# A change to a kernel

A Trainium2 kernel in raw Bass. Each change is traced through the code before it is run; then its result is given, and at the end why.

## The inputs

The reference program's inputs, by name, type and shape:

~~~text
x: float32 [8, 256, 512]
cond_2048: float32 [8, 512]
L0_cond_Wq: float32 [256, 256]
L0_cond_Wk: float32 [256, 256]
L0_cond_Wv: float32 [256, 256]
L0_cond_b: float32 [1]
L0_ffn_gate_W_packed: int32 [4096, 256]
L0_ffn_gate_scales: float32 [4096, 16]
L0_ffn_up_W_packed: int32 [4096, 256]
L0_ffn_up_scales: float32 [4096, 16]
L0_ffn_down_W_packed: int32 [512, 2048]
L0_ffn_down_scales: float32 [512, 128]
~~~

## The kernel

This version passes the check below. Parts that the changes do not touch are left out, as marked.

~~~python
from contextlib import ExitStack
import concourse.bass as bass
import numpy as np
from concourse import mybir
P = 128
B, C, T = 8, 256, 512
F = 4096
NHEAD, DH = 16, 16
CK = C // P
TT = T // P
BLOCK = 32
QUADS = NHEAD // 4
UNIT_HEADS = P // DH
HALF = 64
SLOTS = NHEAD // 2
SEED_ROW = 48
MAX_ROW = 51
STACK_ROWS = 53
SEED_Q = 1024.0
MASK_K = 32768.0
MAX_K = 16.0
SCORE_SCALE = DH ** -0.5
Y_SCALE = 64.0
W_SCALE = 64.0
I_SCALE = 64.0
CODE_SCALE = 2.0 ** 14
UNITS = F // P
GROUP = 4
CHUNKS = B * C // 512
STEPS = CHUNKS * UNITS
RING = 2 * GROUP
IN_RING = GROUP + 1
AHEAD_UNITS = 3
LAST_CHUNK = (CHUNKS - 1) * UNITS
LAST_SHARED = LAST_CHUNK // GROUP - 1
SOLO = 2
WORDS = 2 * P + 2 * P + 256
DQ_STEPS = 5
STACK_DMAS = 10
MAX_DMAS = 4
def build(nc, x, mask, bias, wq, wk, wv, packed, scales, out):
    f32, f16, u32 = mybir.dt.float32, mybir.dt.float16, mybir.dt.uint32
    ALU, ACT, AX = mybir.AluOpType, mybir.ActivationFunctionType, mybir.AxisListType
    ctx = ExitStack()
    with ctx:
        def sb(name, shape, dt):
            return ctx.enter_context(nc.sbuf_tensor(name, shape, dt))
        def ps(name, shape, dt):
            return ctx.enter_context(nc.psum_tensor(name, shape, dt))
        def sem(name):
            return ctx.enter_context(nc.semaphore(name))
        y_hi = sb("y_hi", [P, TT, 4 * C], f16)
        y_lo = sb("y_lo", [P, TT, 4 * C], f16)
        w_ring = sb("w_ring", [P, RING, 2, 2, WORDS], f16)
# ... lines 55 to 59 left out
        w_dram = nc.dram_tensor("w_parts", [UNITS, P, 2, 2, WORDS], f16, kind="Internal").ap()
        big = sb("big", [P, 8192], f32)
# ... lines 62 to 76 left out
        gelu = sb("gelu", [P, 2, T], f32)
        inter = sb("inter", [P, T], f32)
# ... lines 79 to 84 left out
        any_key = sb("any_key", [P, B], f32)
        any_now = sb("any_now", [P, 1], f32)
        in_hi = sb("in_hi", [P, IN_RING, T], f16)
        in_lo = sb("in_lo", [P, IN_RING, T], f16)
        x_parts = [sb("x_hi", [P, 2, T], f16), sb("x_lo", [P, 2, T], f16)]
        w_proj = [big[:, 6400 + i * 512:6400 + (i + 1) * 512].rearrange("p (k o) -> p k o", k=CK) for i in range(3)]
        mask_all = big[:, 0:B * T]
        mask_b = big[0:B, 4096:4608]
        mask_s = big[0:B, 4608:5120]
        any_b = big[0:B, 5120:5121]
        bias_b = big[0:B, 5121:5122]
        bias_s = big[0:B, 5122:5123]
        bias_hi = big[0:B, 5124:5125].bitcast(f16)[:, 0:1]
        bias_lo = big[0:B, 5125:5126]
        seed = big[0:B, 5632:5632 + 768].bitcast(f16).rearrange("b (r t) -> b r t", r=3)
        seed_dram = nc.dram_tensor("seed_rows", [B, 3, T], f16, kind="Internal").ap()
        qk_dram = nc.dram_tensor("qk_parts", [2, 4, DH, UNIT_HEADS, T], f16, kind="Internal").ap()
        psum = ps("psum", [P, 8, 512], f32)
        p_score, p_max, p_av, p_misc = psum[:, 0:4, :], psum[:, 4:6, :], psum[:, 6, :], psum[:, 7, :]
        def gate_bank(u):
            return psum[:, 0 if u > LAST_CHUNK and u % 2 else 2, :]
        def up_bank(u):
            return psum[:, 1 if u > LAST_CHUNK and u % 2 else 3, :]
        def out_bank(j, r):
            return psum[:, 2 + r % 2 if j < LAST_SHARED else 4 + r, :]
        proj_in = [sem(f"proj_in{i}") for i in range(3)]
        ident_in = sem("ident_in")
        mask_in = sem("mask_in")
        masks_in = sem("masks_in")
        seed_in = sem("seed_in")
        setup = sem("setup")
        fixed = sem("fixed")
        dve_own = sem("dve_own")
        any_set = sem("any_set")
        seed_out = sem("seed_out")
# ... lines 120 to 145 left out
        y_lo_s = sem("y_lo_s")
# ... lines 147 to 151 left out
        acc_in = sem("acc_in")
        w_out = [sem(f"w_out{i}") for i in range(RING)]
        w_in = [sem(f"w_in{i}") for i in range(RING)]
        gate_mm = sem("gate_mm")
        up_mm = sem("up_mm")
        gelu_s = sem("gelu_s")
        inter_s = sem("inter_s")
        in_hi_s = sem("in_hi_s")
        in_lo_s = sem("in_lo_s")
        sum_mm = sem("sum_mm")
        acc_add = sem("acc_add")
# ... lines 163 to 165 left out
        block = ctx.enter_context(nc.Block())
        AHEAD = 10
        PLAN = (
            "F1 A2 m A3 m AO m S00 S01 V1a m m S10 V1b V1h m S11 m Y S20 MT MH XH YN m m ML S21 MV A0 m m A1 m "
            "S30 m S31 m Q0a m Q0b m Q0h Q0l",
            "X A2 m S00 m d0 K0a K0b m K0h S01 m S10 m A3 K0l AO m m S11 Y m MT MH ML S20 MV m S21 m Q1a YN m Q1b "
            "Q1h m S30 Q1l A0 m m A1 m S31 m",
            "S00 K1a m S01 m K1b K1h m S10 m F0 K1l S11 m A2 m d1 A3 MT AO m MH m S20 ML Y m S21 MV m V0a YN m "
            "S30 m S31 A0 m m A1 m m",
            "S00 m S01 d2 m A2 m m V0b S10 V0h m m A3 m AO S11 m MT m S20 m Y YN MH m ML U G1 S21 MV m S30 A0 m S31 m "
            "A1 m wh m wl",
        )
        SHARED_PLAN = (
            "S00 m m A2 | V1a | S01 m m A3 | V1b | V1h AO S10 m m | | S11 m m | MT Y MH XH ML YN | S20 m m A0 | MV | "
# ... lines 180 to 187 left out
        WORK = ("Q0", "K0", "Q1", "K1", "V0", "V1")
# ... lines 189 to 212 left out
        def attention():
            for b in range(B):
                yield b, 0, "any", None
                for g in range(QUADS):
                    for step, arg in plan(g, b == 0, b == B - 1, b >= SOLO):
                        yield b, g, step, arg
            for step in "| A2 | A3 | AO | | Y | YN".split():
                yield B, 0, step, None
        def ffn(c):
            for u in range(UNITS * c, UNITS * (c + 1)):
                for step in ("G0", "G1", "G2", "G3", "U0", "U1", "U2", "U3"):
                    yield u, step, None
                if u >= GROUP and u % GROUP == 0:
                    for r in range(4):
                        for i in range(GROUP):
                            yield u, "D", (u // GROUP - 1, r, i)
            if c == CHUNKS - 1:
                for step in ("G0", "G1"):
                    yield STEPS, step, None
                for r in range(4):
                    for i in range(GROUP):
                        yield STEPS, "D", (STEPS // GROUP - 1, r, i)
        def schedule():
            steps = list(attention())
            ready = [n + 1 for n, (b, g, step, _) in enumerate(steps) if step == "YN" and g == 0 and b >= 2 and b % 2 == 0]
            for b, g, step, arg in steps[:ready[0]]:
                yield "attention", b, g, step, arg
            for c in range(CHUNKS):
                rest = list(ffn(c))
                span = steps[ready[c]:ready[c + 1]] if c < CHUNKS - 1 else []
                left = sum(step == "|" for _, _, step, _ in span)
                for b, g, step, arg in span:
                    yield "attention", b, g, step, arg
                    if step == "|":
                        count = len(rest) // left
                        left -= 1
                        for u, name, part in rest[:count]:
                            yield "ffn", u, None, name, part
                        rest = rest[count:]
                for u, name, part in rest:
                    yield "ffn", u, None, name, part
        def wait_from(eng, sem, value):
            if not isinstance(value, int) or value > 0:
                eng.wait_ge(sem, value)
        def wait_apart(eng, spare, sem, value):
            eng.wait_ge(sem, value)
            eng.reg_mov(spare, 0)
        def group_free(eng, n):
            wait_from(eng, sum_mm, 4 * (n // GROUP - 1))
        def pair(value):
            return float(np.array([value, value], np.float16).view(np.float32)[0])
        def load_x(sp, b):
            sp.dma_start(x_in, x[b].rearrange("(k p) t -> p k t", p=P)).then_inc(x_loaded, 16)
        def load_unit(sp, n):
            wait_from(sp, w_f_s, n - 1)
            sp.dma_start(dq_packed[:, n % 2], packed[n]).then_inc(dq_in[n % 2], 16)
            sp.dma_start(dq_scales[:, n % 2],
                         scales[n].unsqueeze(1).broadcast_to([8, 16, WORDS])).then_inc(dq_in[n % 2], 16)
        def spill_unit(sp, n):
            sp.wait_ge(w_lo_s, n + 1)
            sp.dma_start(w_dram[n], w_ring[:, n % RING]).then_inc(w_out[n % RING], 16)
        def reload_unit(sp, n):
            group_free(sp, n)
            if n < UNITS + RING:
                sp.wait_ge(w_out[n % RING], 16 * (UNITS // RING))
            sp.dma_start(w_ring[:, n % RING], w_dram[n % UNITS]).then_inc(w_in[n % RING], 16)
        def store_rows(sp, c):
            for r in range(4):
                sp.wait_ge(acc_add, 4 * ((c + 1) * UNITS // GROUP - 1) + r + 1)
                sp.dma_start(out[(4 * c + r) * P:(4 * c + r + 1) * P, :], acc[:, r, :]).then_inc(stored, 16)
        def load_rows(sp, c):
            wait_from(sp, stored, 64 * c)
            sp.dma_start(acc[:, :, :], x.rearrange("b (k p) t -> p (b k) t", p=P)[:, 4 * c:4 * c + 4, :]).then_inc(acc_in, 16)
        def store_qk(sp, b, u, side):
            sp.wait_ge(qk_lo, 4 * b + 2 * u + side + 1)
            for n in (2 * side, 2 * side + 1):
                sp.dma_start(qk_dram[u, n].rearrange("r h q -> h r q"), parts[:, u, n]).then_inc(qk_out[u], 16)
        def fill_stack(sp, b, side, u, again):
            sp.wait_ge(qk_out[u], 64 * b + 64)
            if again:
                sp.wait_ge(score_mm, 32 * (b - 2) + 16 * u + 16)
            slots = slice(4 * u, 4 * u + 4)
            for e in range(2):
                r, heads = HALF * e, slice(4 * e, 4 * e + 4)
                sp.dma_start(q_stack[r:r + 32, side, slots, :],
                             qk_dram[u, 0:1, :, heads].broadcast_to([2, DH, 4, T])).then_inc(stack_in[u], 16)
                sp.dma_start(q_stack[r + 32:r + 48, side, slots, :], qk_dram[u, 1, :, heads]).then_inc(stack_in[u], 16)
                sp.dma_start(k_stack[r:r + 32, side, slots, :], qk_dram[u, 2:4, :, heads]).then_inc(stack_in[u], 16)
                sp.dma_start(k_stack[r + 32:r + 48, side, slots, :], qk_dram[u, 2, :, heads]).then_inc(stack_in[u], 16)
                sp.dma_start(k_stack[r + SEED_ROW:r + SEED_ROW + 3, side, slots, :],
                             seed_dram[b].unsqueeze(1).broadcast_to([3, 4, T])).then_inc(stack_in[u], 16)
# ... lines 304 to 310 left out
        def weight_f(pool, n):
            pool.wait_ge(dq_step, DQ_STEPS * n + DQ_STEPS)
            wait_from(pool, w_lo_s, n)
            nc.gpsimd.tensor_tensor(dq_w[:, :, :], dq_code[:, :, :].bitcast(f16),
                                    dq_scales[:, n % 2].unsqueeze(1).broadcast_to([P, 2, WORDS]),
                                    ALU.mult).then_inc(w_f_s, 1)
        def weight_hi(act, n):
            if n >= RING:
                group_free(act, n)
                act.wait_ge(w_out[n % RING], 16 * (n // RING))
            act.wait_ge(w_f_s, n + 1)
            nc.scalar.activation(w_ring[:, n % RING, 0], dq_w[:, :, :], ACT.Copy,
                                 scale=CODE_SCALE * W_SCALE).then_inc(w_hi_s, 1)
        def weight_lo(dve, n):
            dve.wait_ge(w_hi_s, n + 1)
            nc.vector.scalar_tensor_tensor(out=w_ring[:, n % RING, 1], in0=dq_w[:, :, :], scalar=CODE_SCALE * W_SCALE,
                                           in1=w_ring[:, n % RING, 0], op0=ALU.mult,
                                           op1=ALU.subtract).then_inc(w_lo_s, 1)
        def decode(dve, n, k):
            done, raw = DQ_STEPS * n, dq_packed[:, n % 2]
            if k == 0:
                dve.wait_ge(dq_in[n % 2], 32 * (n // 2) + 32)
                wait_from(dve, w_f_s, n)
            if k < 2:
                nc.vector.tensor_scalar(dq_code[:, k], raw, 9 - 4 * k, 0x0E000E00, ALU.logical_shift_left,
                                        ALU.bitwise_and).then_inc(dq_step, 1)
                nc.vector.tensor_scalar(dq_sign[:, k], raw, 12 - 4 * k, 0x80008000, ALU.logical_shift_left,
                                        ALU.bitwise_and).then_inc(dq_step, 1)
            else:
                dve.wait_ge(dq_step, done + 4)
                nc.vector.tensor_tensor(dq_code[:, :, :], dq_sign[:, :, :], dq_code[:, :, :],
                                        ALU.bitwise_or).then_inc(dq_step, 1)
        @block.sync
        def _(sp):
            load_x(sp, 0)
            for i, w in enumerate((wq, wk, wv)):
                sp.dma_start(w_proj[i], w.rearrange("(k p) o -> p k o", p=P)).then_inc(proj_in[i], 16)
            load_unit(sp, 0)
            load_unit(sp, 1)
            sp.wait_ge(setup, 4)
            sp.wait_ge(fixed, 2)
            sp.dma_start(seed_dram, seed).then_inc(seed_out, 16)
            store_qk(sp, 0, 0, 0)
            store_qk(sp, 0, 0, 1)
            sp.wait_ge(x_lo_s, 1)
            sp.wait_ge(v_proj, 1)
            load_x(sp, 1)
            sp.wait_ge(seed_out, 16)
            fill_stack(sp, 0, 0, 0, False)
            move_max(sp, 0, 0, 0)
            load_rows(sp, 0)
            for kind, b, g, step, arg in schedule():
                if kind == "ffn":
                    u, c = b, b // UNITS
                    if step == "G0" and u < STEPS:
                        if u + AHEAD_UNITS + 1 < UNITS:
                            load_unit(sp, u + AHEAD_UNITS + 1)
                        if UNITS <= u + GROUP - 1 < STEPS:
                            reload_unit(sp, u + GROUP - 1)
                    elif step == "U2" and u + AHEAD_UNITS - 1 < UNITS:
                        for n in range(0 if u == 0 else u + AHEAD_UNITS - 1, u + AHEAD_UNITS):
                            spill_unit(sp, n)
                    elif step == "U0" and c and u % UNITS == 1:
                        store_rows(sp, c - 1)
                    elif step == "G2" and c and u % UNITS == 2:
                        load_rows(sp, c)
                elif step == "X":
                    if b + 2 < B:
# ... lines 379 to 385 left out
                    fill_stack(sp, b, b % 2, 1, False)
                elif step == "G1":
                    fill_stack(sp, b + 1, 1 - b % 2, 1, b > 0)
                elif step == "U" and b < SOLO:
                    load_unit(sp, b + 2)
            store_rows(sp, CHUNKS - 1)
            sp.wait_ge(stored, 64 * CHUNKS)
        @block.gpsimd
        def _(pool):
            for e in range(2):
                nc.gpsimd.memset(k_stack[HALF * e + 32:HALF * e + 64].bitcast(f32), pair(MAX_K)).then_inc(fixed, 1)
                pool.wait_ge(fixed, e + 1)
            nc.gpsimd.memset(v_rows[:, :, :, :], 0.0).then_inc(fixed, 1)
            pool.wait_ge(fixed, 3)
# ... lines 400 to 405 left out
            def split_y(b, g):
                q = 4 * b + g
                hi, lo = (y[:, :, b % 4 * C + g // 2 * P:b % 4 * C + g // 2 * P + P].rearrange(
                    "p t (e l c) -> p t e l c", e=2, l=2)[:, :, :, g % 2, :] for y in (y_hi, y_lo))
                f = y_f[:, :, :].rearrange("p t (e c) -> p t e c", e=2)
                if b >= 4:
                    pool.wait_ge(up_mm, UNITS * (b // 2 - 1))
                wait_apart(pool, pool_spare, y_norm, q + 1)
                nc.gpsimd.tensor_copy(hi, f).then_inc(y_hi_s, 1)
                wait_apart(pool, pool_spare, y_hi_s, q + 1)
                nc.gpsimd.tensor_tensor(lo, f, hi, ALU.subtract).then_inc(y_lo_s, 1)
            def x_low(b):
                pool.wait_ge(x_hi_s, b + 1)
                nc.gpsimd.tensor_tensor(x_parts[1][:, :, :], x_in, x_parts[0][:, :, :],
                                        ALU.subtract).then_inc(x_lo_s, 1)
            x_low(0)
            weight_f(pool, 0)
            def inter_low(u):
                wait_apart(pool, pool_spare, in_hi_s, u + 1)
                nc.gpsimd.tensor_tensor(in_lo[:, u % IN_RING, :], inter[:, :], in_hi[:, u % IN_RING, :],
                                        ALU.subtract).then_inc(in_lo_s, 1)
            for kind, b, g, step, arg in schedule():
                if kind == "ffn":
# ... lines 429 to 434 left out
                    split_y(*((b, g - 1) if g else (b - 1, 3)))
                elif step == "XH":
                    x_low(b + 1)
                elif step == "d2" and b < SOLO:
                    weight_f(pool, b + 1)
        @block.scalar
        def _(act):
            def qk_part(b, side, u, first, bank):
                n = 4 * b + 2 * u + side
                if not first:
                    act.wait_ge(qk_out[u], 64 * b)
                    if side == 0 and u == 0:
                        act.wait_ge(any_set, b + 1)
                act.wait_ge(qk_proj, n + 1)
                scale = (1.0 if first else 1.0 / W_SCALE) if side else any_now[:, :]
                nc.scalar.activation(qk[side][u][0], bank, ACT.Copy, scale=scale).then_inc(qk_hi, 1)
# ... lines 451 to 457 left out
            def x_high(b):
                act.wait_ge(x_loaded, 16 * b + 16)
                wait_from(act, v_proj, 2 * b)
                nc.scalar.copy(x_parts[0][:, :, :], x_in).then_inc(x_hi_s, 1)
            def max_part(b, g, first):
                q = 4 * b + g
                act.wait_ge(max_t, q + 1)
                if not (first and g == 0):
                    act.wait_ge(max_in, 16 * MAX_DMAS * q)
                nc.scalar.activation(max_rows[0][:, :], p_misc[0:16, 0:P], ACT.Copy,
                                     scale=-1.0 / MAX_K).then_inc(max_hi_s, 1)
            act.dma_start(mask_all[:, 0:T], mask[0].partition_broadcast(P)).then_inc(mask_in, 16)
            act.dma_start(mask_b, mask).then_inc(seed_in, 16)
            act.dma_start(bias_b, bias.partition_broadcast(B)).then_inc(seed_in, 16)
            act.dma_start(mask_all[:, T:],
                          mask[1:].rearrange("b t -> (b t)").partition_broadcast(P)).then_inc(masks_in, 16)
            act.wait_ge(any_set, 1)
            for u in range(2):
                for side in range(2):
# ... lines 477 to 480 left out
            for i in range(3):
                act.wait_ge(proj_in[i], 16)
                nc.scalar.activation(w_parts[i][0], w_proj[i], ACT.Copy, scale=W_SCALE).then_inc(wp_hi_s, 1)
            store_qk(act, 0, 1, 0)
            store_qk(act, 0, 1, 1)
            weight_hi(act, 0)
            max_part(0, 0, True)
            def copy_av(q):
                act.wait_ge(av_done, 4 * q + 4)
                wait_from(act, y_t, q)
                nc.scalar.copy(av_sb[:, :], p_av).then_inc(av_out, 1)
            def gelu_part(u):
                act.wait_ge(gate_mm, u + 1)
                wait_from(act, inter_s, u - 1)
                nc.scalar.activation(gelu[:, u % 2, :], gate_bank(u), ACT.Gelu_apprx_tanh,
                                     scale=1.0 / (Y_SCALE * W_SCALE)).then_inc(gelu_s, 1)
            def inter_high(u):
                act.wait_ge(inter_s, u + 1)
                if u >= IN_RING:
                    act.wait_ge(sum_mm, 4 * ((u - IN_RING) // GROUP + 1))
                nc.scalar.copy(in_hi[:, u % IN_RING, :], inter[:, :]).then_inc(in_hi_s, 1)
            for kind, b, g, step, arg in schedule():
                if kind == "ffn":
                    u = b
                    if step == "G0" and u:
                        inter_high(u - 1)
                    elif step == "G1" and SOLO < u + AHEAD_UNITS - 1 < UNITS:
                        weight_hi(act, u + AHEAD_UNITS - 1)
                    elif step == "G3":
                        gelu_part(u)
# ... lines 511 to 531 left out
                        qk_part(b + 1, "QK".index(step[0]), u, False, p_misc)
                elif step == "XH":
                    x_high(b + 1)
                elif step == "wh" and b < SOLO:
                    weight_hi(act, b + 1)
        @block.vector
        def _(dve):
            for e in range(2):
                nc.vector.memset(q_stack[HALF * e + 32:HALF * e + 64].bitcast(f32), pair(SEED_Q)).then_inc(setup, 1)
            dve.wait_ge(mask_in, 16)
            nc.vector.reduce_max(any_now[:, :], mask_all[:, 0:T], AX.X).then_inc(any_set, 1)
            dve.wait_ge(seed_in, 32)
            nc.vector.reduce_max(any_b, mask_b, AX.X).then_inc(dve_own, 1)
            nc.vector.tensor_scalar(mask_s, mask_b, 1.0, MASK_K, ALU.subtract, ALU.mult).then_inc(dve_own, 1)
            nc.vector.tensor_scalar(bias_s, bias_b, 1.0 / (SCORE_SCALE * SEED_Q), None, ALU.mult).then_inc(dve_own, 1)
            dve.wait_ge(dve_own, 3)
            nc.vector.tensor_scalar(seed[:, 0, :], mask_s, any_b, None, ALU.mult).then_inc(dve_own, 1)
            nc.vector.tensor_scalar(bias_s, bias_s, any_b, None, ALU.mult).then_inc(dve_own, 1)
            dve.wait_ge(dve_own, 5)
            nc.vector.tensor_copy(bias_hi, bias_s).then_inc(dve_own, 1)
# ... lines 552 to 557 left out
            def qk_part(b, side, u, bank, first):
                n = 4 * b + 2 * u + side
                dve.wait_ge(qk_hi, n + 1)
                scale = (1.0 if first else 1.0 / W_SCALE) if side else any_now[:, :]
                nc.vector.scalar_tensor_tensor(out=qk[side][u][1], in0=bank, scalar=scale, in1=qk[side][u][0],
                                               op0=ALU.mult, op1=ALU.subtract).then_inc(qk_lo, 1)
            def reduce_maximum(b, g, n):
                q = 4 * b + g
                if n == 0:
                    wait_from(dve, max_t, q - 1)
                dve.wait_ge(max_mm, 16 * q + n + 1)
                column = 8 * (n % 2) + n // 2
                nc.vector.reduce_max(maxima[:, g % 2, column:column + 1], p_max[:, n % 2, :], AX.X).then_inc(max_red, 1)
# ... lines 571 to 576 left out
            def max_part(b, g):
                q = 4 * b + g
                dve.wait_ge(max_hi_s, q + 1)
                nc.vector.scalar_tensor_tensor(out=max_rows[1][:, :], in0=p_misc[0:16, 0:P], scalar=-1.0 / MAX_K,
                                               in1=max_rows[0][:, :], op0=ALU.mult,
                                               op1=ALU.subtract).then_inc(max_lo_s, 1)
            def normalise(q):
# ... lines 584 to 587 left out
                nc.vector.tensor_tensor(y_f[:, :, :].rearrange("p k (h d) -> p k h d", h=4), y_rows[:, :, :, 0:DH],
                                        y_rec[:, :, :].unsqueeze(3).broadcast_to([P, TT, 4, DH]),
                                        ALU.mult).then_inc(y_norm, 1)
            y_rows = p_av.rearrange("p (k h d) -> p k h d", k=TT, h=4)
            for side, u in ((0, 0), (1, 0), (0, 1), (1, 1)):
                qk_part(0, side, u, psum[:, 2 * u + side, :], True)
            dve.wait_ge(masks_in, 16)
            nc.vector.reduce_max(any_key[:, :], mask_all.rearrange("p (b t) -> p b t", b=B),
                                 AX.X).then_inc(dve_own, 1)
            for i in range(3):
                dve.wait_ge(wp_hi_s, i + 1)
                nc.vector.scalar_tensor_tensor(out=w_parts[i][1], in0=w_proj[i], scalar=W_SCALE, in1=w_parts[i][0],
                                               op0=ALU.mult, op1=ALU.subtract).then_inc(wp_lo_s, 1)
            dve.wait_ge(dve_own, 9)
            nc.vector.tensor_scalar(any_key[:, :], any_key[:, :], 1.0 / W_SCALE, None, ALU.mult).then_inc(dve_own, 1)
            dve.wait_ge(dve_own, 10)
            for k in range(3):
                decode(dve, 0, k)
            for n in range(8):
                reduce_maximum(0, 0, n)
            weight_lo(dve, 0)
            for n in range(8, 16):
                reduce_maximum(0, 0, n)
            max_part(0, 0)
            for n in range(AHEAD):
                reduce_maximum(0, 1, n)
            def inter_part(u):
                dve.wait_ge(gelu_s, u + 1)
                dve.wait_ge(up_mm, u + 1)
                wait_from(dve, in_lo_s, u)
                nc.vector.scalar_tensor_tensor(out=inter[:, :], in0=up_bank(u),
                                               scalar=I_SCALE / (Y_SCALE * W_SCALE),
                                               in1=gelu[:, u % 2, :], op0=ALU.mult, op1=ALU.mult).then_inc(inter_s, 1)
            def add_rows(j, r):
                dve.wait_ge(sum_mm, 4 * j + r + 1)
                if j % (UNITS // GROUP) == 0:
                    dve.wait_ge(acc_in, 16 * (j // (UNITS // GROUP)) + 16)
                else:
                    dve.wait_ge(acc_add, 4 * (j - 1) + r + 1)
                nc.vector.scalar_tensor_tensor(out=acc[:, r, :], in0=out_bank(j, r), scalar=1.0 / (I_SCALE * W_SCALE),
                                               in1=acc[:, r, :], op0=ALU.mult, op1=ALU.add).then_inc(acc_add, 1)
            for kind, b, g, step, arg in schedule():
                if kind == "ffn":
                    u, n = b, b + AHEAD_UNITS
                    if step[0] == "G" and step[1] in "012" and n < UNITS:
                        decode(dve, n, int(step[1]))
                    elif step == "G3" and SOLO < n - 1 < UNITS:
                        weight_lo(dve, n - 1)
                    elif step == "U3":
                        inter_part(u)
# ... lines 638 to 651 left out
                elif step[0:2] in WORK and step[2] == "l":
                    qk_part(b + 1, "QK".index(step[0]), int(step[1]), p_misc, False)
                elif step[0] == "d" and b < SOLO:
                    decode(dve, b + 1, int(step[1]))
                elif step == "wl" and b < SOLO:
                    weight_lo(dve, b + 1)
        @block.tensor
        def _(pe):
            def first_qk(side, u, bank):
# ... lines 661 to 732 left out
            for n in range(16):
                max_tile(0, 0, 0, n, 0)
            pe.wait_ge(v_ready, 1)
            pe.wait_ge(ident_in, 2)
            transpose_maxima(0, 0)
            for n in range(AHEAD):
                max_tile(0, 0, 1, n, 0)
            def three_products(dst, u, cols, k):
                w, c = w_ring[:, u % RING], u // UNITS % 2
                cols = slice(cols + k // 2 * P, cols + k // 2 * P + P)
                hi, lo = (y[:, k, 512 * c:512 * c + 512] for y in (y_hi, y_lo))
                nc.tensor.matmul(dst, w[:, 0, k % 2, cols], hi, start=(k == 0), stop=False)
                nc.tensor.matmul(dst, w[:, 0, k % 2, cols], lo, start=False, stop=False)
                return nc.tensor.matmul(dst, w[:, 1, k % 2, cols], hi, start=False, stop=(k == TT - 1))
            def wait_bank(u, used, freed):
                if u > LAST_CHUNK:
                    wait_from(pe, freed, u - 1)
                elif u > GROUP and u % GROUP == 1:
                    pe.wait_ge(acc_add, 4 * (u // GROUP - 1) + used + 3)
                else:
                    wait_from(pe, freed, u)
            def gate(u, k):
                if k == 0:
                    if u % UNITS == 0:
                        pe.wait_ge(y_lo_s, 8 * (u // UNITS) + 8)
                    if u < UNITS:
                        pe.wait_ge(w_lo_s, u + 1)
                    else:
                        pe.wait_ge(w_in[u % RING], 16 * (u // RING - UNITS // RING) + 16)
                    wait_bank(u, 0, gelu_s)
                last = three_products(gate_bank(u), u, 0, k)
                if k == TT - 1:
                    last.then_inc(gate_mm, 1)
            def up(u, k):
                if k == 0:
                    wait_bank(u, 1, inter_s)
                last = three_products(up_bank(u), u, 2 * P, k)
                if k == TT - 1:
                    last.then_inc(up_mm, 1)
            def down(j, r, i):
                u = GROUP * j + i
                if i == 0:
                    if r == 0:
                        pe.wait_ge(in_lo_s, GROUP * j + GROUP)
                    if j > LAST_SHARED:
                        pe.wait_ge(acc_add, 4 * (j - 1) + r + 1)
                    elif j < LAST_SHARED:
                        if r < 2:
                            pe.wait_ge((gelu_s, inter_s)[r], GROUP * j + GROUP + 1)
                        else:
                            pe.wait_ge(acc_add, 4 * j + r - 1)
                slot = u % RING - u % 2
                w_hi, w_lo = (w_ring[:, slot:slot + 2, p, u % 2, 4 * P:4 * P + 256] for p in range(2))
                dst, rows, s = out_bank(j, r), slice(r * P, (r + 1) * P), u % IN_RING
# ... lines 787 to 841 left out
def kernel(**inputs):
# ... lines 843 to 866 left out
    args = {k: nc.dram_tensor(k, v.shape, mybir.dt.from_np(v.dtype), kind="ExternalInput").ap()
            for k, v in arrays.items()}
    out = nc.dram_tensor("out", (B * C, T), mybir.dt.float32, kind="ExternalOutput").ap()
# ... lines 870 to 874 left out
~~~

## The check

Each version is built for the chip and then run in the instruction-level simulator with its race detector on. The run must end, and the outputs must be finite and agree with the reference within bounds. A version can fail by a data race, a semaphore race, a deadlock, NaN or inf, wrong values, a read of memory that it has not written, or a refusal by the build. The simulator fills memory that was never written with NaN and refuses most reads of bytes that still belong to an earlier tile.

## Change 1, to the kernel above

~~~diff
--- before.py
+++ after.py
@@ -27,13 +27,21 @@
 UNITS = F // P
 GROUP = 4
 CHUNKS = B * C // 512
-STEPS = CHUNKS * UNITS
+EARLY = 8
+VISITS = ([(n, 0, 0, 256) for n in range(EARLY)] + [(n, 0, 0, 512) for n in range(EARLY, UNITS)]
+          + [(n, 0, 256, 512) for n in range(EARLY)]
+          + [(n, c, 0, 512) for c in range(1, CHUNKS) for n in range(UNITS)])
+STEPS = len(VISITS)
+SEGMENTS = [0, EARLY] + [UNITS * c + EARLY for c in range(1, CHUNKS)] + [STEPS]
+ROWS = [range(VISITS[s][2] // P, VISITS[s][3] // P) for s in range(0, STEPS, 4)]
+ADD_ORDER = [(j, r) for j, rows in enumerate(ROWS) for r in rows]
+ADD_NO = {key: n + 1 for n, key in enumerate(ADD_ORDER)}
 RING = 2 * GROUP
 IN_RING = GROUP + 1
 AHEAD_UNITS = 3
-LAST_CHUNK = (CHUNKS - 1) * UNITS
+LAST_CHUNK = SEGMENTS[-2]
 LAST_SHARED = LAST_CHUNK // GROUP - 1
-SOLO = 2
+SOLO = 1
 WORDS = 2 * P + 2 * P + 256
 DQ_STEPS = 5
 STACK_DMAS = 10
@@ -88,7 +96,7 @@
         in_lo = sb("in_lo", [P, IN_RING, T], f16)
         x_parts = [sb("x_hi", [P, 2, T], f16), sb("x_lo", [P, 2, T], f16)]
         w_proj = [big[:, 6400 + i * 512:6400 + (i + 1) * 512].rearrange("p (k o) -> p k o", k=CK) for i in range(3)]
-        mask_all = big[:, 0:B * T]
+        mask_all = big[:, 0:T]
         mask_b = big[0:B, 4096:4608]
         mask_s = big[0:B, 4608:5120]
         any_b = big[0:B, 5120:5121]
@@ -97,6 +105,7 @@
         bias_hi = big[0:B, 5124:5125].bitcast(f16)[:, 0:1]
         bias_lo = big[0:B, 5125:5126]
         seed = big[0:B, 5632:5632 + 768].bitcast(f16).rearrange("b (r t) -> b r t", r=3)
+        any_dram = nc.dram_tensor("any_keys", [B, 1], f32, kind="Internal").ap()
         seed_dram = nc.dram_tensor("seed_rows", [B, 3, T], f16, kind="Internal").ap()
         qk_dram = nc.dram_tensor("qk_parts", [2, 4, DH, UNIT_HEADS, T], f16, kind="Internal").ap()
         psum = ps("psum", [P, 8, 512], f32)
@@ -110,7 +119,8 @@
         proj_in = [sem(f"proj_in{i}") for i in range(3)]
         ident_in = sem("ident_in")
         mask_in = sem("mask_in")
-        masks_in = sem("masks_in")
+        any_out = sem("any_out")
+        any_in = sem("any_in")
         seed_in = sem("seed_in")
         setup = sem("setup")
         fixed = sem("fixed")
@@ -166,14 +176,14 @@
         block = ctx.enter_context(nc.Block())
         AHEAD = 10
         PLAN = (
-            "F1 A2 m A3 m AO m S00 S01 V1a m m S10 V1b V1h m S11 m Y S20 MT MH XH YN m m ML S21 MV A0 m m A1 m "
-            "S30 m S31 m Q0a m Q0b m Q0h Q0l",
-            "X A2 m S00 m d0 K0a K0b m K0h S01 m S10 m A3 K0l AO m m S11 Y m MT MH ML S20 MV m S21 m Q1a YN m Q1b "
-            "Q1h m S30 Q1l A0 m m A1 m S31 m",
-            "S00 K1a m S01 m K1b K1h m S10 m F0 K1l S11 m A2 m d1 A3 MT AO m MH m S20 ML Y m S21 MV m V0a YN m "
-            "S30 m S31 A0 m m A1 m m",
-            "S00 m S01 d2 m A2 m m V0b S10 V0h m m A3 m AO S11 m MT m S20 m Y YN MH m ML U G1 S21 MV m S30 A0 m S31 m "
-            "A1 m wh m wl",
+            "F1 A2 m A3 m AO m S00 S01 V1a d00 m d01 m d02 S10 V1b V1h m S11 m Y S20 MT MH XH YN m h0 m ML S21 MV A0 l0 m m A1 m "
+            "S30 m S31 m Q0a m Q0b m Q0h Q0l L2",
+            "X A2 m S00 m d10 K0a K0b m K0h S01 d11 m S10 m A3 K0l AO m m S11 Y m MT MH ML S20 MV m S21 m Q1a YN m Q1b "
+            "Q1h m S30 Q1l A0 m d12 m A1 m S31 m",
+            "S00 K1a m h1 S01 m K1b l1 K1h m S10 m F0 K1l S11 m A2 m d20 A3 MT AO m MH m S20 ML Y m S21 MV m V0a YN m "
+            "S30 m S31 A0 d21 m m A1 d22 m m",
+            "S00 m S01 m A2 m m V0b S10 V0h m m A3 m AO S11 m MT m S20 m Y YN MH m ML G1 S21 MV L3 m h2 S30 A0 m S31 m "
+            "A1 m l2 m",
         )
         SHARED_PLAN = (
             "S00 m m A2 | V1a | S01 m m A3 | V1b | V1h AO S10 m m | | S11 m m | MT Y MH XH ML YN | S20 m m A0 | MV | "
@@ -216,30 +226,34 @@
                 for g in range(QUADS):
                     for step, arg in plan(g, b == 0, b == B - 1, b >= SOLO):
                         yield b, g, step, arg
-            for step in "| A2 | A3 | AO | | Y | YN".split():
+            for step in "| A2 | A3 | AO | | Y | YN | |".split():
                 yield B, 0, step, None
         def ffn(c):
-            for u in range(UNITS * c, UNITS * (c + 1)):
+            for u in range(SEGMENTS[c], SEGMENTS[c + 1]):
                 for step in ("G0", "G1", "G2", "G3", "U0", "U1", "U2", "U3"):
                     yield u, step, None
                 if u >= GROUP and u % GROUP == 0:
-                    for r in range(4):
+                    for r in ROWS[u // GROUP - 1]:
                         for i in range(GROUP):
                             yield u, "D", (u // GROUP - 1, r, i)
-            if c == CHUNKS - 1:
+            if c == len(SEGMENTS) - 2:
                 for step in ("G0", "G1"):
                     yield STEPS, step, None
-                for r in range(4):
-                    for i in range(GROUP):
+                for i in range(GROUP):
+                    for r in ROWS[-1]:
                         yield STEPS, "D", (STEPS // GROUP - 1, r, i)
         def schedule():
             steps = list(attention())
-            ready = [n + 1 for n, (b, g, step, _) in enumerate(steps) if step == "YN" and g == 0 and b >= 2 and b % 2 == 0]
+            ready = []
+            for n, (b, g, step, _) in enumerate(steps):
+                if step == "YN" and g == 0 and (b == 1 or b >= 2 and b % 2 == 0):
+                    places = [m for m in range(n, len(steps)) if steps[m][2] == "|"]
+                    ready.append(places[1] + 1)
             for b, g, step, arg in steps[:ready[0]]:
                 yield "attention", b, g, step, arg
-            for c in range(CHUNKS):
+            for c in range(len(SEGMENTS) - 1):
                 rest = list(ffn(c))
-                span = steps[ready[c]:ready[c + 1]] if c < CHUNKS - 1 else []
+                span = steps[ready[c]:ready[c + 1]] if c + 1 < len(ready) else []
                 left = sum(step == "|" for _, _, step, _ in span)
                 for b, g, step, arg in span:
                     yield "attention", b, g, step, arg
@@ -258,7 +272,8 @@
             eng.wait_ge(sem, value)
             eng.reg_mov(spare, 0)
         def group_free(eng, n):
-            wait_from(eng, sum_mm, 4 * (n // GROUP - 1))
+            if n >= RING:
+                eng.wait_ge(sum_mm, ADD_NO[n // GROUP - 2, ROWS[n // GROUP - 2][-1]])
         def pair(value):
             return float(np.array([value, value], np.float16).view(np.float32)[0])
         def load_x(sp, b):
@@ -271,14 +286,15 @@
         def spill_unit(sp, n):
             sp.wait_ge(w_lo_s, n + 1)
             sp.dma_start(w_dram[n], w_ring[:, n % RING]).then_inc(w_out[n % RING], 16)
-        def reload_unit(sp, n):
-            group_free(sp, n)
-            if n < UNITS + RING:
-                sp.wait_ge(w_out[n % RING], 16 * (UNITS // RING))
-            sp.dma_start(w_ring[:, n % RING], w_dram[n % UNITS]).then_inc(w_in[n % RING], 16)
+        def reload_unit(sp, s):
+            group_free(sp, s)
+            if s < UNITS + RING:
+                sp.wait_ge(w_out[s % RING], 16 * (UNITS // RING))
+            sp.dma_start(w_ring[:, s % RING], w_dram[VISITS[s][0]]).then_inc(w_in[s % RING], 16)
         def store_rows(sp, c):
             for r in range(4):
-                sp.wait_ge(acc_add, 4 * ((c + 1) * UNITS // GROUP - 1) + r + 1)
+                sp.wait_ge(acc_add, max(ADD_NO[j, r] for j in range(SEGMENTS[c + 2] // GROUP)
+                                       if VISITS[GROUP * j][1] == c and r in ROWS[j]))
                 sp.dma_start(out[(4 * c + r) * P:(4 * c + r + 1) * P, :], acc[:, r, :]).then_inc(stored, 16)
         def load_rows(sp, c):
             wait_from(sp, stored, 64 * c)
@@ -345,23 +361,28 @@
             load_x(sp, 0)
             for i, w in enumerate((wq, wk, wv)):
                 sp.dma_start(w_proj[i], w.rearrange("(k p) o -> p k o", p=P)).then_inc(proj_in[i], 16)
-            load_unit(sp, 0)
-            load_unit(sp, 1)
+            sp.wait_ge(dve_own, 2)
+            sp.dma_start(any_dram, any_b).then_inc(any_out, 16)
             sp.wait_ge(setup, 4)
             sp.wait_ge(fixed, 2)
             sp.dma_start(seed_dram, seed).then_inc(seed_out, 16)
             store_qk(sp, 0, 0, 0)
             store_qk(sp, 0, 0, 1)
+            sp.wait_ge(seed_out, 16)
+            fill_stack(sp, 0, 0, 0, False)
             sp.wait_ge(x_lo_s, 1)
             sp.wait_ge(v_proj, 1)
             load_x(sp, 1)
-            sp.wait_ge(seed_out, 16)
-            fill_stack(sp, 0, 0, 0, False)
+            sp.wait_ge(any_out, 16)
+            sp.dma_start(any_key[:, :], any_dram.rearrange("b o -> (b o)").partition_broadcast(P)).then_inc(any_in, 16)
+            load_unit(sp, 0)
+            load_unit(sp, 1)
             move_max(sp, 0, 0, 0)
             load_rows(sp, 0)
             for kind, b, g, step, arg in schedule():
                 if kind == "ffn":
-                    u, c = b, b // UNITS
+                    u = b
+                    c = VISITS[u][1] if u < STEPS else CHUNKS
                     if step == "G0" and u < STEPS:
                         if u + AHEAD_UNITS + 1 < UNITS:
                             load_unit(sp, u + AHEAD_UNITS + 1)
@@ -370,9 +391,9 @@
                     elif step == "U2" and u + AHEAD_UNITS - 1 < UNITS:
                         for n in range(0 if u == 0 else u + AHEAD_UNITS - 1, u + AHEAD_UNITS):
                             spill_unit(sp, n)
-                    elif step == "U0" and c and u % UNITS == 1:
+                    elif step == "U0" and c and u == SEGMENTS[c + 1] + 1:
                         store_rows(sp, c - 1)
-                    elif step == "G2" and c and u % UNITS == 2:
+                    elif step == "G2" and c and u == SEGMENTS[c + 1] + 2:
                         load_rows(sp, c)
                 elif step == "X":
                     if b + 2 < B:
@@ -386,8 +407,8 @@
                     fill_stack(sp, b, b % 2, 1, False)
                 elif step == "G1":
                     fill_stack(sp, b + 1, 1 - b % 2, 1, b > 0)
-                elif step == "U" and b < SOLO:
-                    load_unit(sp, b + 2)
+                elif step in ("L2", "L3") and b < SOLO:
+                    load_unit(sp, int(step[1]))
             store_rows(sp, CHUNKS - 1)
             sp.wait_ge(stored, 64 * CHUNKS)
         @block.gpsimd
@@ -409,7 +430,7 @@
                     "p t (e l c) -> p t e l c", e=2, l=2)[:, :, :, g % 2, :] for y in (y_hi, y_lo))
                 f = y_f[:, :, :].rearrange("p t (e c) -> p t e c", e=2)
                 if b >= 4:
-                    pool.wait_ge(up_mm, UNITS * (b // 2 - 1))
+                    pool.wait_ge(up_mm, SEGMENTS[b // 2])
                 wait_apart(pool, pool_spare, y_norm, q + 1)
                 nc.gpsimd.tensor_copy(hi, f).then_inc(y_hi_s, 1)
                 wait_apart(pool, pool_spare, y_hi_s, q + 1)
@@ -419,10 +440,10 @@
                 nc.gpsimd.tensor_tensor(x_parts[1][:, :, :], x_in, x_parts[0][:, :, :],
                                         ALU.subtract).then_inc(x_lo_s, 1)
             x_low(0)
-            weight_f(pool, 0)
             def inter_low(u):
                 wait_apart(pool, pool_spare, in_hi_s, u + 1)
-                nc.gpsimd.tensor_tensor(in_lo[:, u % IN_RING, :], inter[:, :], in_hi[:, u % IN_RING, :],
+                cols = slice(*VISITS[u][2:])
+                nc.gpsimd.tensor_tensor(in_lo[:, u % IN_RING, cols], inter[:, cols], in_hi[:, u % IN_RING, cols],
                                         ALU.subtract).then_inc(in_lo_s, 1)
             for kind, b, g, step, arg in schedule():
                 if kind == "ffn":
@@ -435,8 +456,8 @@
                     split_y(*((b, g - 1) if g else (b - 1, 3)))
                 elif step == "XH":
                     x_low(b + 1)
-                elif step == "d2" and b < SOLO:
-                    weight_f(pool, b + 1)
+                elif step in ("d02", "d12", "d22") and b < SOLO:
+                    weight_f(pool, int(step[1]))
         @block.scalar
         def _(act):
             def qk_part(b, side, u, first, bank):
@@ -466,11 +487,9 @@
                     act.wait_ge(max_in, 16 * MAX_DMAS * q)
                 nc.scalar.activation(max_rows[0][:, :], p_misc[0:16, 0:P], ACT.Copy,
                                      scale=-1.0 / MAX_K).then_inc(max_hi_s, 1)
-            act.dma_start(mask_all[:, 0:T], mask[0].partition_broadcast(P)).then_inc(mask_in, 16)
+            act.dma_start(mask_all, mask[0].partition_broadcast(P)).then_inc(mask_in, 16)
             act.dma_start(mask_b, mask).then_inc(seed_in, 16)
             act.dma_start(bias_b, bias.partition_broadcast(B)).then_inc(seed_in, 16)
-            act.dma_start(mask_all[:, T:],
-                          mask[1:].rearrange("b t -> (b t)").partition_broadcast(P)).then_inc(masks_in, 16)
             act.wait_ge(any_set, 1)
             for u in range(2):
                 for side in range(2):
@@ -483,7 +502,6 @@
                 nc.scalar.activation(w_parts[i][0], w_proj[i], ACT.Copy, scale=W_SCALE).then_inc(wp_hi_s, 1)
             store_qk(act, 0, 1, 0)
             store_qk(act, 0, 1, 1)
-            weight_hi(act, 0)
             max_part(0, 0, True)
             def copy_av(q):
                 act.wait_ge(av_done, 4 * q + 4)
@@ -492,19 +510,22 @@
             def gelu_part(u):
                 act.wait_ge(gate_mm, u + 1)
                 wait_from(act, inter_s, u - 1)
-                nc.scalar.activation(gelu[:, u % 2, :], gate_bank(u), ACT.Gelu_apprx_tanh,
+                cols = slice(*VISITS[u][2:])
+                nc.scalar.activation(gelu[:, u % 2, cols], gate_bank(u)[:, cols], ACT.Gelu_apprx_tanh,
                                      scale=1.0 / (Y_SCALE * W_SCALE)).then_inc(gelu_s, 1)
             def inter_high(u):
                 act.wait_ge(inter_s, u + 1)
                 if u >= IN_RING:
-                    act.wait_ge(sum_mm, 4 * ((u - IN_RING) // GROUP + 1))
-                nc.scalar.copy(in_hi[:, u % IN_RING, :], inter[:, :]).then_inc(in_hi_s, 1)
+                    j = (u - IN_RING) // GROUP
+                    act.wait_ge(sum_mm, ADD_NO[j, ROWS[j][-1]])
+                cols = slice(*VISITS[u][2:])
+                nc.scalar.copy(in_hi[:, u % IN_RING, cols], inter[:, cols]).then_inc(in_hi_s, 1)
             for kind, b, g, step, arg in schedule():
                 if kind == "ffn":
                     u = b
                     if step == "G0" and u:
                         inter_high(u - 1)
-                    elif step == "G1" and SOLO < u + AHEAD_UNITS - 1 < UNITS:
+                    elif step == "G1" and AHEAD_UNITS <= u + AHEAD_UNITS - 1 < UNITS:
                         weight_hi(act, u + AHEAD_UNITS - 1)
                     elif step == "G3":
                         gelu_part(u)
@@ -532,14 +553,14 @@
                         qk_part(b + 1, "QK".index(step[0]), u, False, p_misc)
                 elif step == "XH":
                     x_high(b + 1)
-                elif step == "wh" and b < SOLO:
-                    weight_hi(act, b + 1)
+                elif step in ("h0", "h1", "h2") and b < SOLO:
+                    weight_hi(act, int(step[1]))
         @block.vector
         def _(dve):
             for e in range(2):
                 nc.vector.memset(q_stack[HALF * e + 32:HALF * e + 64].bitcast(f32), pair(SEED_Q)).then_inc(setup, 1)
             dve.wait_ge(mask_in, 16)
-            nc.vector.reduce_max(any_now[:, :], mask_all[:, 0:T], AX.X).then_inc(any_set, 1)
+            nc.vector.reduce_max(any_now[:, :], mask_all, AX.X).then_inc(any_set, 1)
             dve.wait_ge(seed_in, 32)
             nc.vector.reduce_max(any_b, mask_b, AX.X).then_inc(dve_own, 1)
             nc.vector.tensor_scalar(mask_s, mask_b, 1.0, MASK_K, ALU.subtract, ALU.mult).then_inc(dve_own, 1)
@@ -591,39 +612,34 @@
             y_rows = p_av.rearrange("p (k h d) -> p k h d", k=TT, h=4)
             for side, u in ((0, 0), (1, 0), (0, 1), (1, 1)):
                 qk_part(0, side, u, psum[:, 2 * u + side, :], True)
-            dve.wait_ge(masks_in, 16)
-            nc.vector.reduce_max(any_key[:, :], mask_all.rearrange("p (b t) -> p b t", b=B),
-                                 AX.X).then_inc(dve_own, 1)
             for i in range(3):
                 dve.wait_ge(wp_hi_s, i + 1)
                 nc.vector.scalar_tensor_tensor(out=w_parts[i][1], in0=w_proj[i], scalar=W_SCALE, in1=w_parts[i][0],
                                                op0=ALU.mult, op1=ALU.subtract).then_inc(wp_lo_s, 1)
-            dve.wait_ge(dve_own, 9)
-            nc.vector.tensor_scalar(any_key[:, :], any_key[:, :], 1.0 / W_SCALE, None, ALU.mult).then_inc(dve_own, 1)
-            dve.wait_ge(dve_own, 10)
-            for k in range(3):
-                decode(dve, 0, k)
-            for n in range(8):
-                reduce_maximum(0, 0, n)
-            weight_lo(dve, 0)
-            for n in range(8, 16):
+            for n in range(16):
                 reduce_maximum(0, 0, n)
             max_part(0, 0)
             for n in range(AHEAD):
                 reduce_maximum(0, 1, n)
+            dve.wait_ge(any_in, 16)
+            nc.vector.tensor_scalar(any_key[:, :], any_key[:, :], 1.0 / W_SCALE, None, ALU.mult).then_inc(dve_own, 1)
+            dve.wait_ge(dve_own, 9)
             def inter_part(u):
                 dve.wait_ge(gelu_s, u + 1)
                 dve.wait_ge(up_mm, u + 1)
                 wait_from(dve, in_lo_s, u)
-                nc.vector.scalar_tensor_tensor(out=inter[:, :], in0=up_bank(u),
+                cols = slice(*VISITS[u][2:])
+                nc.vector.scalar_tensor_tensor(out=inter[:, cols], in0=up_bank(u)[:, cols],
                                                scalar=I_SCALE / (Y_SCALE * W_SCALE),
-                                               in1=gelu[:, u % 2, :], op0=ALU.mult, op1=ALU.mult).then_inc(inter_s, 1)
+                                               in1=gelu[:, u % 2, cols], op0=ALU.mult, op1=ALU.mult).then_inc(inter_s, 1)
             def add_rows(j, r):
-                dve.wait_ge(sum_mm, 4 * j + r + 1)
-                if j % (UNITS // GROUP) == 0:
-                    dve.wait_ge(acc_in, 16 * (j // (UNITS // GROUP)) + 16)
+                dve.wait_ge(sum_mm, ADD_NO[j, r])
+                c = VISITS[GROUP * j][1]
+                earlier = [ADD_NO[m, r] for m in range(j) if VISITS[GROUP * m][1] == c and r in ROWS[m]]
+                if earlier:
+                    dve.wait_ge(acc_add, earlier[-1])
                 else:
-                    dve.wait_ge(acc_add, 4 * (j - 1) + r + 1)
+                    dve.wait_ge(acc_in, 16 * c + 16)
                 nc.vector.scalar_tensor_tensor(out=acc[:, r, :], in0=out_bank(j, r), scalar=1.0 / (I_SCALE * W_SCALE),
                                                in1=acc[:, r, :], op0=ALU.mult, op1=ALU.add).then_inc(acc_add, 1)
             for kind, b, g, step, arg in schedule():
@@ -631,7 +647,7 @@
                     u, n = b, b + AHEAD_UNITS
                     if step[0] == "G" and step[1] in "012" and n < UNITS:
                         decode(dve, n, int(step[1]))
-                    elif step == "G3" and SOLO < n - 1 < UNITS:
+                    elif step == "G3" and AHEAD_UNITS <= n - 1 < UNITS:
                         weight_lo(dve, n - 1)
                     elif step == "U3":
                         inter_part(u)
@@ -652,9 +668,9 @@
                 elif step[0:2] in WORK and step[2] == "l":
                     qk_part(b + 1, "QK".index(step[0]), int(step[1]), p_misc, False)
                 elif step[0] == "d" and b < SOLO:
-                    decode(dve, b + 1, int(step[1]))
-                elif step == "wl" and b < SOLO:
-                    weight_lo(dve, b + 1)
+                    decode(dve, int(step[1]), int(step[2]))
+                elif step in ("l0", "l1", "l2") and b < SOLO:
+                    weight_lo(dve, int(step[1]))
         @block.tensor
         def _(pe):
             def first_qk(side, u, bank):
@@ -738,9 +754,10 @@
             for n in range(AHEAD):
                 max_tile(0, 0, 1, n, 0)
             def three_products(dst, u, cols, k):
-                w, c = w_ring[:, u % RING], u // UNITS % 2
+                _, c, first, end = VISITS[u]
+                w, dst = w_ring[:, u % RING], dst[:, first:end]
                 cols = slice(cols + k // 2 * P, cols + k // 2 * P + P)
-                hi, lo = (y[:, k, 512 * c:512 * c + 512] for y in (y_hi, y_lo))
+                hi, lo = (y[:, k, 512 * (c % 2) + first:512 * (c % 2) + end] for y in (y_hi, y_lo))
                 nc.tensor.matmul(dst, w[:, 0, k % 2, cols], hi, start=(k == 0), stop=False)
                 nc.tensor.matmul(dst, w[:, 0, k % 2, cols], lo, start=False, stop=False)
                 return nc.tensor.matmul(dst, w[:, 1, k % 2, cols], hi, start=False, stop=(k == TT - 1))
@@ -748,13 +765,14 @@
                 if u > LAST_CHUNK:
                     wait_from(pe, freed, u - 1)
                 elif u > GROUP and u % GROUP == 1:
-                    pe.wait_ge(acc_add, 4 * (u // GROUP - 1) + used + 3)
+                    j = u // GROUP - 1
+                    pe.wait_ge(acc_add, ADD_NO[j, ROWS[j][len(ROWS[j]) - 2 + used]])
                 else:
                     wait_from(pe, freed, u)
             def gate(u, k):
                 if k == 0:
-                    if u % UNITS == 0:
-                        pe.wait_ge(y_lo_s, 8 * (u // UNITS) + 8)
+                    if u in SEGMENTS:
+                        pe.wait_ge(y_lo_s, (4, 8, 16, 24, 32)[SEGMENTS.index(u)])
                     if u < UNITS:
                         pe.wait_ge(w_lo_s, u + 1)
                     else:
@@ -770,17 +788,17 @@
                 if k == TT - 1:
                     last.then_inc(up_mm, 1)
             def down(j, r, i):
-                u = GROUP * j + i
+                u, n = GROUP * j + i, r - ROWS[j][0]
+                if n == 0:
+                    pe.wait_ge(in_lo_s, u + 1)
                 if i == 0:
-                    if r == 0:
-                        pe.wait_ge(in_lo_s, GROUP * j + GROUP)
                     if j > LAST_SHARED:
-                        pe.wait_ge(acc_add, 4 * (j - 1) + r + 1)
+                        pe.wait_ge(acc_add, ADD_NO[j - 1, r])
                     elif j < LAST_SHARED:
-                        if r < 2:
-                            pe.wait_ge((gelu_s, inter_s)[r], GROUP * j + GROUP + 1)
+                        if n < 2:
+                            pe.wait_ge((gelu_s, inter_s)[n], GROUP * j + GROUP + 1)
                         else:
-                            pe.wait_ge(acc_add, 4 * j + r - 1)
+                            pe.wait_ge(acc_add, ADD_NO[j, r - 2])
                 slot = u % RING - u % 2
                 w_hi, w_lo = (w_ring[:, slot:slot + 2, p, u % 2, 4 * P:4 * P + 256] for p in range(2))
                 dst, rows, s = out_bank(j, r), slice(r * P, (r + 1) * P), u % IN_RING
~~~

### Trace

1. The diff, hunk by hunk.
- Constants: `VISITS`, `SEGMENTS`, `ROWS`, `ADD_ORDER`, `ADD_NO`; `LAST_CHUNK` changes and `SOLO` goes from 2 to 1.
- `mask_all` shrinks to `big[:, 0:T]`; `any_dram` is added; `masks_in` is replaced by `any_out` and `any_in`.
- `PLAN`: decode, high and low work for units 0 to 2 and the `L2`, `L3` loads move into batch 0.
- Attention tail, `ffn`, `schedule`: segments, rows per group, new `ready` points.
- `group_free`, `reload_unit`, `store_rows`: counts from `ADD_NO`.
- Sync prologue: `any_b` goes out to DRAM, `any_key` comes in; `fill_stack` moves up and `load_unit` 0, 1 move down.
- Pool, Scalar, Vector: column slices, moved weight work, the `any_key` reduction removed, `add_rows` rewritten.
- Tensor: `three_products`, `wait_bank`, `gate`, `down`.

2. Constants by hand. `CHUNKS` = 4. `STEPS` = 8 + 24 + 8 + 96 = 136. `SEGMENTS` = [0, 8, 40, 72, 104, 136]. `LAST_CHUNK` = 104, `LAST_SHARED` = 25. Groups 0 and 1 have rows 0, 1; groups 2 to 7 have rows 0 to 3; groups 8 and 9 have rows 2, 3; groups 10 to 33 have all four. All boundaries are multiples of 4, so no group or unit pair mixes column ranges.

3. `any_key`. Who writes it now? Sync waits `dve_own` 2; the first increment is the `any_b` reduction and the second is `mask_s`. The Trainium skill states the VectorE queue is strict FIFO, and these increments come from that one queue, so 2 covers `any_b`. The DRAM write is followed by `sp.wait_ge(any_out, 16)` before the broadcast read, and the Vector engine waits `any_in` 16 before scaling. The Trainium skill says the full 16 means all data has landed. The shapes are [8,1] to 8 elements broadcast over 128 partitions, matching `[P, B]`. Ordered.

4. `dve_own` totals. The old code's reduction was the 9th increment and the scale the 10th, so eight precede. Now the scale is the 9th and `dve.wait_ge(dve_own, 9)` fits.

5. Prologue cycle? `fill_stack(sp, 0, 0, 0, False)` needs `qk_out[0]` 64: two `store_qk` calls of two DMAs give 4 x 16. `any_in` comes after `v_proj` 1, which needs `x_loaded` and `proj_in`, not the Vector engine's `any_in` wait. `reduce_maximum(0, 0, n)` needs no `any_in`. `move_max` waits on nothing later. No cycle appears.

6. Weight units in batch 0. `load_unit` 0 and 1 have no effective wait. d00 to d02 raise `dq_step` to 5; `weight_f(0)` gives `w_f_s` 1; h0, then l0 give `w_lo_s` 1. `L2` waits `w_f_s` 1. d10 waits `dq_in[1]` 32 and `w_f_s` 1; `weight_f(1)` waits `w_lo_s` 1, set in quad 0. h1 and l1 precede d20, which needs `dq_in[0]` 64 from `L2` and `w_f_s` 2. `weight_f(2)` needs `w_lo_s` 2, from l1. `L3` needs `w_f_s` 2. Then h2, l2. Every producer precedes its waiter in plan order. At ffn u = 0 `decode(3, 0)` finds unit 3 loaded, and `weight_hi` starts at u = 1 with n = 3.

7. Banks with `SOLO` = 1. `gate(0)` writes bank 2, `wait_bank` gives no wait. Could a batch 0 score still be read there? `y_lo_s` 4 is awaited, and it follows normalisation of all four quads of batch 0. Batch 1 takes the shared plan. How `scores` chooses banks is left out, so its dependence on the new `SOLO` is not settled here.

8. Y columns. Segment 0 reads columns 0 to 255 (batch 0) while batch 1 writes 256 to 511, disjoint. Segments wait 4, 8, 16, 24, 32. Batch 4 overwrites chunk 0 after `up_mm` 40 = `SEGMENTS[2]`; batch 6 after 72. Could Pool block before the Tensor engine reaches visit 39? Segment 1 ends two bars after batch 4's quad 0 `YN`; `split_y(4, 0)` comes at quad 1's `YN`. The printed start of the shared plan has those two bars after `YN` inside the same quad.

9. `ready` has five entries (b = 1, 2, 4, 6, 8) and there are five segments. The tail gained two bars, so `places[1]` exists for b = 8. The last segment has an empty span.

10. Down banks. For j = 0 at u = 4: r = 0 uses bank 2 after `gelu_s` 5; r = 1 uses bank 3 after `inter_s` 5. Gate 5 waits `ADD_NO[0, 0]`, up 5 waits `ADD_NO[0, 1]`. For j = 8, r = 2 is n = 0 and bank 2, r = 3 is bank 3; gate 37 waits the add of r = 2. For j = 2, r = 2 waits `ADD_NO[2, 0]`. At j = 25 banks 4 to 7 come after the `y_lo_s` 32 wait of `gate(104)`.

11. Last group: i is outer, r inner. At i = 0 each r waits `ADD_NO[32, r]`; banks 4 + r differ, so four open accumulations do not clear each other's bits. Each i waits `in_lo_s` u + 1 at n = 0. The sums end in r order at i = 3, matching `ADD_NO`.

12. Stale halves? Early visits write columns 0 to 255 of `gelu`, `inter`, `in_hi`, `in_lo`; `down` reads rows 0 and 1 there. Visits 32 to 39 write and read 256 to 511. `ROWS` closes any read of unwritten halves. `inter_high(5)` waits the last add number of group 0, so the ring of five stays guarded.

13. Rings. s = 32 reloads at u = 29 and waits group 6, whose D steps were at u = 28, and `w_out[0]` 64 (unit 24 spilled at u = 22). s = 39 at u = 36 waits `w_out[7]` 64 (unit 31 at u = 29). Gate 40 waits `w_in[0]` 32. s = 40 reloads unit 0 again, after its spill was observed.

14. Output. `add_rows(2, 2)` has no earlier add and waits `acc_in` 16; `add_rows(8, 2)` waits its group 7 add. `store_rows(0)` at u = 41 takes group 7 for rows 0, 1 and group 9 for rows 2, 3; D for group 9 is at u = 40. `load_rows(1)` waits `stored` 64; group 10 waits `acc_in` 32.

15. Weighing. No printed line yields a fault. The riskiest new access is the early write of banks 2 and 3 by `gate(0)` and `up(0)` while batch 1 runs, closed by the `y_lo_s` 4 wait together with the shared plan. The remaining doubt lies in omitted lines that may depend on `SOLO` or the new plan tokens. A pass is forecast.

Verdict before the run: it passes the check (chance of passing: 77 in 100).

### Result

The version passed the check. It also gave the right result on a Trainium2 chip.

## Why change 1 passed

A near version deadlocked:

~~~text
DeadlockException: Deadlock detected!
simulate(): machine quiescent with 41 timeline(s) still parked — deadlock:
  core 0 I-148: parked on SemWait { wait: SyncWait { sync_type: semaphore, id: 120, ant_name: Some("qk_lo"), wait_mode: sem_ge_imm, wait_value: Some(9), wait_reg: None }, receive_overhead_ns: 0 }
  core 0 I-1742: parked on SemWait { wait: SyncWait { sync_type: semaphore, id: 165, ant_name: Some("gate_mm"), wait_mode: sem_ge_imm, wait_value: Some(1), wait_reg: None }, receive_overhead_ns: 8 }
[cut]
~~~

From that version to this one:

~~~diff
--- before.py
+++ after.py
@@ -178,10 +178,10 @@
         PLAN = (
             "F1 A2 m A3 m AO m S00 S01 V1a d00 m d01 m d02 S10 V1b V1h m S11 m Y S20 MT MH XH YN m h0 m ML S21 MV A0 l0 m m A1 m "
-            "S30 m S31 m Q0a m Q0b m Q0h Q0l U",
+            "S30 m S31 m Q0a m Q0b m Q0h Q0l L2",
             "X A2 m S00 m d10 K0a K0b m K0h S01 d11 m S10 m A3 K0l AO m m S11 Y m MT MH ML S20 MV m S21 m Q1a YN m Q1b "
             "Q1h m S30 Q1l A0 m d12 m A1 m S31 m",
             "S00 K1a m h1 S01 m K1b l1 K1h m S10 m F0 K1l S11 m A2 m d20 A3 MT AO m MH m S20 ML Y m S21 MV m V0a YN m "
             "S30 m S31 A0 d21 m m A1 d22 m m",
-            "S00 m S01 m A2 m m V0b S10 V0h m m A3 m AO S11 m MT m S20 m Y YN MH m ML G1 S21 MV m h2 S30 A0 m S31 m "
+            "S00 m S01 m A2 m m V0b S10 V0h m m A3 m AO S11 m MT m S20 m Y YN MH m ML G1 S21 MV L3 m h2 S30 A0 m S31 m "
             "A1 m l2 m",
         )
@@ -408,6 +408,6 @@
                 elif step == "G1":
                     fill_stack(sp, b + 1, 1 - b % 2, 1, b > 0)
-                elif step == "U" and b < SOLO:
-                    load_unit(sp, 2)
+                elif step in ("L2", "L3") and b < SOLO:
+                    load_unit(sp, int(step[1]))
             store_rows(sp, CHUNKS - 1)
             sp.wait_ge(stored, 64 * CHUNKS)
~~~

The change moves the weight loads of batch 0, and every unit must still be loaded by some line. Sync's prologue loads units 0 and 1. The feed-forward loop calls `load_unit(sp, u + AHEAD_UNITS + 1)`, so it starts at unit 4. Units 2 and 3 must therefore come from the plan, through `L2`, `L3` and `load_unit(sp, int(step[1]))`.

The near version had a single `U` with `load_unit(sp, 2)`, so nothing loaded unit 3. At u = 0, Vector's `decode(3, 0)` waits for `dq_in[1]` to reach 64. Unit 1 gives only 32. Unit 5 also increments `dq_in[1]`, but its load waits `w_f_s` 4, which needs `weight_f(3)` and so `decode(3, ...)`. That is a cycle, fixed by the code.

The cut message does not name `dq_in`. Its two waits fit as likely consequences: `qk_lo` 9 is `store_qk` for batch 2 (4 * 2 + 1), produced by Vector; `gate_mm` 1 is `gelu_part(0)`, with Tensor likely held behind attention work that needs Vector.

Here `L3` waits `w_f_s` 2, set by `weight_f(1)` at `d12` two quads earlier, so it can go and `dq_in[1]` reaches 64. The simulator passed, and a separate run on a Trainium2 chip gave the right result.

The trace in hindsight. The forecast was right. Step 6 decided it: it follows each load and says near its end that "`decode(3, 0)` finds unit 3 loaded". It does not write out the count, 32 + 32 = 64 on `dq_in[1]`, nor say that the loop's own loads begin at unit 4.



Step 5 rested on left-out lines for `move_max` and for what `v_proj` needs. Step 8 assumed the step name at which `split_y` runs. Step 7 left the score banks open, and step 15 then ranked them as the riskiest access, although the near failure lay in the loads. The pass settles these doubts for this version in the simulator: no deadlock, race or wrong value was reported.

To carry over. When a change moves prefetch loads between a prologue, a plan string and a loop, list which line loads each unit number and total each semaphore's increments up to the first wait in the loop.
